# A change to a kernel

A Trainium2 kernel in Tile for eight cores. Each change is traced through the code before it is run; then its result is given, and at the end why.

## The inputs

From the reference program:

~~~python
kernel_name = 'mk_adaln_ffn_d1_seqx_r4_35b4e8'
~~~

The reference program's inputs, by name, type and shape, before any split over the cores:

~~~text
x: bfloat16 [128, 64, 1024]
cond_128: bfloat16 [128, 128]
L0_cond_W0: bfloat16 [128, 128]
L0_cond_b0: bfloat16 [128]
L0_cond_W1: bfloat16 [128, 128]
L0_cond_b1: bfloat16 [128]
L0_cond_W2: bfloat16 [128, 8]
L0_cond_b2: bfloat16 [8]
L0_cond_weight: bfloat16 [8, 64, 64, 1]
L0_cond_bias_k: bfloat16 [8, 64]
L0_ffn_W_base: bfloat16 [1024, 1024]
L0_ffn_b_base: bfloat16 [1024]
L0_ffn_W_router: bfloat16 [8, 1024]
L0_ffn_A: bfloat16 [8, 16, 1024]
L0_ffn_B: bfloat16 [8, 1024, 16]
~~~

## The kernel

This version passes the check below.

~~~python
from concourse import mybir
from concourse.libnrt import CoreAddress, logical_to_physical_core_id
from concourse.replica_groups import get_dma_mask_from_physical
BF = mybir.dt.bfloat16
F32 = mybir.dt.float32
U32 = mybir.dt.uint32
ACT = mybir.ActivationFunctionType
ALU = mybir.AluOpType
E = mybir.EngineType
AX = mybir.AxisListType
NT = 8
def input_shard_spec():
    eight = ("core_a", "core_b", "hbm")
    return {
        "x": (eight, None, None),
        "cond_128": (eight, None),
        "L0_ffn_W_base": (None, eight),
        "L0_ffn_W_router": (None, eight),
        "L0_ffn_A": (None, None, eight),
        "L0_ffn_B": (eight, None, None),
    }
def kernel(tc, ins, outs):
    nc = tc.nc
    x, out = ins["x"], outs[0]
    V, S, P, T = nc.vector, nc.scalar, nc.gpsimd, nc.tensor
    with tc.sbuf_pool(name="const", bufs=1) as cp, tc.sbuf_pool(name="work", bufs=2) as wp, \
            tc.psum_pool(name="psum", bufs=1) as pp:
        def ct(shape, dt, name):
            return cp.tile(shape, dt, name=name)
        def ps(shape, dt, tag, bufs):
            return pp.tile(shape, dt, tag=tag, bufs=bufs, name=tag)
        cond = ct([16, 128], BF, "cond")
        W0 = ct([128, 128], BF, "W0")
        W1 = ct([128, 128], BF, "W1")
        W2 = ct([128, 8], BF, "W2")
        b0 = ct([128, 1], BF, "b0")
        b1 = ct([128, 1], BF, "b1")
        b2 = ct([1, 8], BF, "b2")
        wk = ct([128, 4, 64], BF, "wk")
        bk = ct([8, 64], BF, "bk")
        bb = ct([128, 1024], BF, "bb")
        An = ct([128, 128], BF, "An")
        Rn = ct([8, 128], BF, "Rn")
        Bn = ct([128, 8, 16], BF, "Bn")
        Wn = ct([128, 2, 512], BF, "Wn")
        xt = [ct([128, 1024], BF, f"xt{i}") for i in range(NT)]
        sd = nc.sync.dma_start
        ad = nc.scalar.dma_start
        gd = nc.gpsimd.dma_start
        Wd = ins["L0_ffn_W_base"][:].rearrange("(c p j) k -> c p (j k)", c=2, p=128)
        def xload(t):
            sd(out=xt[t][:], in_=x[2 * t:2 * t + 2].rearrange("b i d -> (b i) d"))
        ident = ct([128, 128], BF, "ident")
        P.memset(ident[:], 1.0)
        P.affine_select(out=ident[:], in_=ident[:], pattern=[[-1, 128]], compare_op=ALU.is_equal,
                        fill=0.0, base=0, channel_multiplier=1)
        sd(out=cond[:], in_=ins["cond_128"][:, :])
        ad(out=W0[:], in_=ins["L0_cond_W0"][:, :])
        sd(out=Wn[:, 0], in_=Wd[0])
        ad(out=b0[:], in_=ins["L0_cond_b0"][:].unsqueeze(1))
        gd(out=An[:], in_=ins["L0_ffn_A"][:].rearrange("e r d -> (e r) d"))
        gd(out=Rn[:], in_=ins["L0_ffn_W_router"][:, :])
        sd(out=b1[:], in_=ins["L0_cond_b1"][:].unsqueeze(1))
        ad(out=W1[:], in_=ins["L0_cond_W1"][:, :])
        sd(out=W2[:], in_=ins["L0_cond_W2"][:, :])
        sd(out=Wn[:, 1], in_=Wd[1])
        gd(out=b2[:], in_=ins["L0_cond_b2"][:].unsqueeze(0))
        gd(out=wk[:], in_=ins["L0_cond_weight"][:].rearrange("k (g s) i c -> g k s (i c)", g=16))
        gd(out=bk[:], in_=ins["L0_cond_bias_k"][:, :])
        xload(0)
        sd(out=Bn[:], in_=ins["L0_ffn_B"][:].rearrange("e (p j) r -> (e p) j r", p=128))
        sd(out=bb[:], in_=ins["L0_ffn_b_base"][:].unsqueeze(0).to_broadcast([128, 1024]))
        for t in range(1, NT):
            xload(t)
        gmask = ct([128, 16], BF, "gmask")
        P.memset(gmask[:], 1.0)
        P.affine_select(out=gmask[:], in_=gmask[:], pattern=[[-8, 16]], compare_op=ALU.is_ge,
                        fill=0.0, base=0, channel_multiplier=1)
        P.affine_select(out=gmask[:], in_=gmask[:], pattern=[[8, 16]], compare_op=ALU.is_ge,
                        fill=0.0, base=7, channel_multiplier=-1)
        iota = ct([128, 8], F32, "iota")
        P.iota(iota[:], pattern=[[1, 8]], base=0, channel_multiplier=0,
               allow_small_or_imprecise_dtypes=True)
        ones = ct([8, 128], BF, "ones")
        V.memset(ones[:], 1.0)
        warm = ct([1, 1], F32, "warm")
        S.activation(warm[:], ones[0:1, 0:1], ACT.Gelu)
        wm = [ct([128, 648], BF, "wm0"), ct([128, 512], BF, "wm1")]
        WA = [ct([128, 8, 648], BF, "WA0"), ct([128, 8, 512], BF, "WA1")]
        bm = ct([16, 1024], BF, "bm")
        BT = ct([128, 1024], BF, "BT")
        recv = [ct([128, 7, 1024], BF, f"recv{t}") for t in range(NT)]
        bd = ct([128, NT, 64], BF, "bd")
        agb = ct([128, 16, 64], F32, "agb")
        zT, hw, hT, xb, op = {}, {}, {}, {}, {}
        osb = xt
        shared = [r[:] for r in recv] + [WA[0][:], WA[1][:], BT[:]]
        with tc.collective(replica_groups=[list(range(8))], shared_outs=shared, sems=19) as cc:
            cT = ps([128, 16], BF, "h", 1)
            T.transpose(cT[:], cond[:], ident[:16, :16])
            condT = ct([128, 16], BF, "condT")
            V.tensor_copy(condT[:], cT[:])
            h1p = ps([128, 16], F32, "h", 1)
            T.matmul(h1p[:], W0[:], condT[:], start=True, stop=True)
            h1 = ct([128, 16], BF, "h1")
            S.activation(h1[:], h1p[:], ACT.Gelu, bias=b0[:])
            def wtrans(c):
                tp = ps([128, 4, 128], BF, "o", 4)
                for j in range(4):
                    T.transpose(tp[:, j], Wn[:, c, j * 128:(j + 1) * 128], ident[:])
                V.tensor_copy(wm[c][:, :512].rearrange("k (p j) -> k p j", j=4),
                              tp[:].rearrange("k j p -> k p j"))
            wtrans(0)
            h2p = ps([128, 16], F32, "h", 1)
            T.matmul(h2p[:], W1[:], h1[:], start=True, stop=True)
            h2 = ct([128, 16], BF, "h2")
            S.activation(h2[:], h2p[:], ACT.Gelu, bias=b1[:])
            tp = ps([128, 136], BF, "o", 4)
            T.transpose(tp[:, :128], An[:], ident[:])
            T.transpose(tp[:, 128:], Rn[:], ident[:8, :8])
            V.tensor_copy(wm[0][:, 512:], tp[:])
            cc.remote_dma_broadcast_einops(WA[0][:], wm[0][:], remote_sem=cc.sems[0], repeat="R p f -> S p R f")
            lp = ps([16, 8], F32, "h", 1)
            T.matmul(lp[:], ones[0:1, :16], b2[:], start=True, stop=False)
            T.matmul(lp[:], h2[:], W2[:], start=False, stop=True)
            nm = ct([16, 1], F32, "nm")
            V.tensor_reduce(nm[:], lp[:], AX.X, ALU.max)
            dl = ct([16, 8], F32, "dl")
            V.tensor_scalar(dl[:], lp[:], nm[:], None, ALU.subtract)
            th = ct([16, 8], F32, "th")
            S.activation(th[:], dl[:], ACT.Tanh, scale=0.5)
            den = ct([16, 8], F32, "den")
            V.tensor_scalar(den[:], th[:], -1.0, 1.0, ALU.mult, ALU.add)
            V.reciprocal(den[:], den[:])
            ex = ct([16, 8], F32, "ex")
            sm = ct([16, 1], F32, "sm")
            V.scalar_tensor_tensor(ex[:], th[:], 1.0, den[:], ALU.add, ALU.mult, accum_out=sm[:])
            V.reciprocal(sm[:], sm[:])
            attr = ct([16, 16, 8], BF, "attr")
            V.tensor_scalar(attr[:], ex[:].unsqueeze(1).to_broadcast([16, 16, 8]), sm[:], None, ALU.mult)
            aT = ps([128, 16], F32, "h", 1)
            T.matmul(aT[:], attr[:].rearrange("b g k -> b (g k)"), ident[:16, :16], start=True, stop=True)
            attbd = ct([128, 16, 16], BF, "attbd")
            abk = ct([8, 16, 64], BF, "abk")
            def blend(lo, hi):
                n = hi - lo
                V.tensor_tensor(attbd[:, :, 2 * lo:2 * hi],
                                aT[:, 2 * lo:2 * hi].unsqueeze(1).to_broadcast([128, 16, 2 * n]),
                                gmask[:].unsqueeze(2).to_broadcast([128, 16, 2 * n]), ALU.mult)
                bp = ps([128, 4, 16, n], F32, "ht", 1)
                for s in range(4):
                    for h in range(2):
                        T.matmul(bp[h * 64:h * 64 + 64, s], wk[:, s],
                                 attbd[:].rearrange("p g (j h) -> p h g j", h=2)[:, h, :, lo:hi],
                                 start=True, stop=True)
                V.tensor_copy(bd[:, lo:hi].rearrange("p j (g s) -> p s g j", s=4), bp[:])
            def aggbias(lo, hi):
                n = hi - lo
                V.tensor_tensor(abk[:, 2 * lo:2 * hi], aT[:8, 2 * lo:2 * hi].unsqueeze(2).to_broadcast([8, 2 * n, 64]),
                                bk[:].unsqueeze(1).to_broadcast([8, 2 * n, 64]), ALU.mult)
                for a in range(2 * lo, 2 * hi, 8):
                    b = min(a + 8, 2 * hi)
                    gp = ps([128, b - a, 64], F32, "z", 2)
                    T.matmul(gp[:], ones[:], abk[:, a:b], start=True, stop=True)
                    S.copy(agb[:, a:b], gp[:])
            def conv(t):
                zT[t] = wp.tile([128, 8, 2, 64], BF, tag="zT", bufs=3, name="zT")
                zp = [ps([128, 8, 64], F32, "z", 2) for _ in range(2)]
                for k in range(8):
                    for b in range(2):
                        r = slice(b * 64, b * 64 + 64)
                        T.matmul(zp[b][:, k], xt[t][r, k * 128:(k + 1) * 128], bd[r, t], start=True, stop=True)
                for b in range(2):
                    V.tensor_tensor(zT[t][:, :, b], zp[b][:],
                                    agb[:, 2 * t + b].unsqueeze(1).to_broadcast([128, 8, 64]), ALU.add)
            def zk(t, k):
                return zT[t][:, k].rearrange("p b o -> p (b o)")
            def hpart(t):
                hp = ps([128, 136], F32, "h", 1)
                for k in range(8):
                    T.matmul(hp[:], zk(t, k), WA[0][:, k, 512:], start=(k == 0), stop=(k == 7))
                lg = hp[:, 128:136]
                mx = wp.tile([128, 8], F32, tag="mx", name="mx")
                V.max(mx[:], lg)
                ix = wp.tile([128, 8], U32, tag="ix", name="ix")
                V.max_index(ix[:], mx[:], lg)
                dd = wp.tile([128, 1], F32, tag="dd", name="dd")
                V.tensor_tensor(dd[:], mx[:, 0:1], mx[:, 1:2], ALU.subtract)
                tt = wp.tile([128, 1], F32, tag="tt", name="tt")
                S.activation(tt[:], dd[:], ACT.Tanh, scale=0.5)
                ixf = wp.tile([128, 2], F32, tag="ixf", name="ixf")
                V.tensor_copy(ixf[:], ix[:, :2])
                o2 = wp.tile([128, 8], F32, tag="o2", name="o2")
                V.tensor_scalar(o2[:], iota[:], ixf[:, 1:2], None, ALU.is_equal)
                su = wp.tile([128, 8], F32, tag="su", name="su")
                V.scalar_tensor_tensor(su[:], iota[:], ixf[:, 0:1], o2[:], ALU.is_equal, ALU.add)
                di = wp.tile([128, 8], F32, tag="di", name="di")
                V.scalar_tensor_tensor(di[:], iota[:], ixf[:, 0:1], o2[:], ALU.is_equal, ALU.subtract)
                c = wp.tile([128, 8], F32, tag="c", name="c")
                V.scalar_tensor_tensor(c[:], di[:], tt[:], su[:], ALU.mult, ALU.add)
                hw[t] = wp.tile([128, 8, 16], BF, tag="hw", name="hw")
                V.tensor_tensor(hw[t][:], hp[:, :128].rearrange("p (e r) -> p e r", r=16),
                                c[:].unsqueeze(2).to_broadcast([128, 8, 16]), ALU.mult)
            def hwT(t):
                htp = ps([128, 128], BF, "ht", 1)
                T.transpose(htp[:], hw[t][:].rearrange("p e r -> p (e r)"), ident[:])
                hT[t] = wp.tile([128, 128], BF, tag="hT", name="hT")
                S.copy(hT[t][:], htp[:])
            def xbias(t):
                xb[t] = wp.tile([128, 1024], F32, tag="xb", bufs=2, name="xb")
                P.tensor_tensor(xb[t][:], xt[t][:], bb[:], ALU.add)
            def main(t, c):
                op[t, c] = ps([128, 512], F32, "o", 4)
                for k in range(8):
                    T.matmul(op[t, c][:], zk(t, k), WA[c][:, k, :512], start=(k == 0), stop=False)
            def fin(t, c):
                s = slice(c * 512, (c + 1) * 512)
                T.matmul(op[t, c][:], hT[t][:], BT[:, s], start=False, stop=True)
                V.tensor_tensor(osb[t][:, s], op[t, c][:], xb[t][:, s], ALU.add)
            of = out[:].rearrange("(r c b) i d -> r c (b i) d", r=8, c=NT)
            wave = 3
            def send(t, c):
                nonlocal wave
                s = slice(c * 512, c * 512 + 512)
                for arm in tc.SwitchCoreId([E.Pool, E.SP], n=128):
                    rank = arm.logical % 8
                    root = arm.logical - rank
                    root_ph = logical_to_physical_core_id(root, 0)
                    if rank == 0:
                        tot = sum(bin(get_dma_mask_from_physical(
                            logical_to_physical_core_id(root + q, 0), root_ph)).count("1") for q in range(1, 8))
                        cc.wait_inc(cc.sems[wave], tot, acquire=[recv[t][:, :, s]])
                        sd(out=of[0, t][:, s], in_=osb[t][:, s])
                        sd(out=of[1:8, t][:, :, s].rearrange("r p d -> p r d"), in_=recv[t][:, :, s])
                    else:
                        dst = CoreAddress.from_physical(root_ph)
                        cc.remote_dma(recv[t][:, rank - 1, s], osb[t][:, s], remote_sem=cc.sems[wave],
                                      pid=dst.pnc, routing_id=dst.rid,
                                      dma_engine_mask=get_dma_mask_from_physical(arm.pa.phys, root_ph))
                wave += 1
            blend(0, 2)
            aggbias(0, 2)
            wtrans(1)
            cc.remote_dma_broadcast_einops(WA[1][:], wm[1][:], remote_sem=cc.sems[1], repeat="R p f -> S p R f")
            xbias(0)
            conv(0)
            tp = ps([16, 8, 128], BF, "o", 4)
            for j in range(8):
                T.transpose(tp[:, j], Bn[:, j], ident[:])
            S.copy(bm[:].rearrange("q (p j) -> q p j", j=8), tp[:].rearrange("q j p -> q p j"))
            cc.remote_dma_broadcast_einops(BT[:], bm[:], remote_sem=cc.sems[2], repeat="R q f -> S (R q) f")
            cc.wait_inc(cc.sems[0], 16, acquire=[WA[0][:]])
            hpart(0)
            main(0, 0)
            blend(2, NT)
            aggbias(2, NT)
            conv(1)
            hwT(0)
            cc.wait_inc(cc.sems[2], 16, acquire=[BT[:]])
            fin(0, 0)
            send(0, 0)
            hpart(1)
            xbias(1)
            cc.wait_inc(cc.sems[1], 16, acquire=[WA[1][:]])
            main(0, 1)
            fin(0, 1)
            send(0, 1)
            for t in range(1, NT):
                if t + 1 < NT:
                    conv(t + 1)
                    xbias(t + 1)
                hwT(t)
                main(t, 0)
                fin(t, 0)
                send(t, 0)
                if t + 1 < NT:
                    hpart(t + 1)
                main(t, 1)
                fin(t, 1)
                send(t, 1)
~~~

## The check

Each version is built for the chip and then run in the instruction-level simulator with its race detector on. The run must end, and the outputs must be finite and agree with the reference within bounds. A version can fail by a data race, a semaphore race, a deadlock, NaN or inf, wrong values, a read of memory that it has not written, or a refusal by the build. The simulator fills memory that was never written with NaN and refuses most reads of bytes that still belong to an earlier tile. Tile gives a tile its slot at its first write; tiles of one tag take their slots in the order in which the code first writes them, while other ready work may be reordered; a deadlock over slots is found when the kernel is built. The race detector takes semaphore waits and drains, with what follows from them, as order. Queue order serves between TensorE's matmuls and transposes, except in the row-tile case below; on another engine it does not order a compute instruction's write after an earlier compute instruction's read, whatever the distance. It also counts as data races, when nothing orders them, two engines on one PSUM bank and 32-partition quadrant, reads included; two matmuls from different row tiles of one tiling mode into one bank and quadrant; and two Pool instructions in which different Q7 cores both read or both write the same 16 partitions, the cores being counted from each operand's start partition. A wait on an engine's compute instruction covers its earlier compute instructions. Most reads of SBUF or PSUM bytes last written under another tensor's name are refused, padding included.

## Change 1, to the kernel above

~~~diff
--- before.py
+++ after.py
@@ -1,3 +1,4 @@
+from contextlib import ExitStack
 from concourse import mybir
 from concourse.libnrt import CoreAddress, logical_to_physical_core_id
 from concourse.replica_groups import get_dma_mask_from_physical
@@ -24,7 +25,7 @@
     x, out = ins["x"], outs[0]
     V, S, P, T = nc.vector, nc.scalar, nc.gpsimd, nc.tensor
     with tc.sbuf_pool(name="const", bufs=1) as cp, tc.sbuf_pool(name="work", bufs=2) as wp, \
-            tc.psum_pool(name="psum", bufs=1) as pp:
+            tc.psum_pool(name="psum", bufs=1) as pp, ExitStack() as order:
         def ct(shape, dt, name):
             return cp.tile(shape, dt, name=name)
         def ps(shape, dt, tag, bufs):
@@ -39,6 +40,7 @@
         wk = ct([128, 4, 64], BF, "wk")
         bk = ct([8, 64], BF, "bk")
         bb = ct([128, 1024], BF, "bb")
+        brow = ct([1, 1024], BF, "brow")
         An = ct([128, 128], BF, "An")
         Rn = ct([8, 128], BF, "Rn")
         Bn = ct([128, 8, 16], BF, "Bn")
@@ -49,42 +51,11 @@
         gd = nc.gpsimd.dma_start
         Wd = ins["L0_ffn_W_base"][:].rearrange("(c p j) k -> c p (j k)", c=2, p=128)
         def xload(t):
-            sd(out=xt[t][:], in_=x[2 * t:2 * t + 2].rearrange("b i d -> (b i) d"))
-        ident = ct([128, 128], BF, "ident")
-        P.memset(ident[:], 1.0)
-        P.affine_select(out=ident[:], in_=ident[:], pattern=[[-1, 128]], compare_op=ALU.is_equal,
-                        fill=0.0, base=0, channel_multiplier=1)
-        sd(out=cond[:], in_=ins["cond_128"][:, :])
-        ad(out=W0[:], in_=ins["L0_cond_W0"][:, :])
-        sd(out=Wn[:, 0], in_=Wd[0])
-        ad(out=b0[:], in_=ins["L0_cond_b0"][:].unsqueeze(1))
-        gd(out=An[:], in_=ins["L0_ffn_A"][:].rearrange("e r d -> (e r) d"))
-        gd(out=Rn[:], in_=ins["L0_ffn_W_router"][:, :])
-        sd(out=b1[:], in_=ins["L0_cond_b1"][:].unsqueeze(1))
-        ad(out=W1[:], in_=ins["L0_cond_W1"][:, :])
-        sd(out=W2[:], in_=ins["L0_cond_W2"][:, :])
-        sd(out=Wn[:, 1], in_=Wd[1])
-        gd(out=b2[:], in_=ins["L0_cond_b2"][:].unsqueeze(0))
-        gd(out=wk[:], in_=ins["L0_cond_weight"][:].rearrange("k (g s) i c -> g k s (i c)", g=16))
-        gd(out=bk[:], in_=ins["L0_cond_bias_k"][:, :])
-        xload(0)
-        sd(out=Bn[:], in_=ins["L0_ffn_B"][:].rearrange("e (p j) r -> (e p) j r", p=128))
-        sd(out=bb[:], in_=ins["L0_ffn_b_base"][:].unsqueeze(0).to_broadcast([128, 1024]))
-        for t in range(1, NT):
-            xload(t)
-        gmask = ct([128, 16], BF, "gmask")
-        P.memset(gmask[:], 1.0)
-        P.affine_select(out=gmask[:], in_=gmask[:], pattern=[[-8, 16]], compare_op=ALU.is_ge,
-                        fill=0.0, base=0, channel_multiplier=1)
-        P.affine_select(out=gmask[:], in_=gmask[:], pattern=[[8, 16]], compare_op=ALU.is_ge,
-                        fill=0.0, base=7, channel_multiplier=-1)
-        iota = ct([128, 8], F32, "iota")
-        P.iota(iota[:], pattern=[[1, 8]], base=0, channel_multiplier=0,
-               allow_small_or_imprecise_dtypes=True)
-        ones = ct([8, 128], BF, "ones")
-        V.memset(ones[:], 1.0)
-        warm = ct([1, 1], F32, "warm")
-        S.activation(warm[:], ones[0:1, 0:1], ACT.Gelu)
+            return sd(out=xt[t][:], in_=x[2 * t:2 * t + 2].rearrange("b i d -> (b i) d"))
+        def after(inst, earlier):
+            tc.add_manual_dep(inst.ins, earlier.ins.name,
+                              mybir.DependencyInfo(mybir.DependencyClass.Sync, mybir.DependencyReason.DATA),
+                              reason="keeps the load behind the exchange")
         wm = [ct([128, 648], BF, "wm0"), ct([128, 512], BF, "wm1")]
         WA = [ct([128, 8, 648], BF, "WA0"), ct([128, 8, 512], BF, "WA1")]
         bm = ct([16, 1024], BF, "bm")
@@ -96,6 +67,40 @@
         osb = xt
         shared = [r[:] for r in recv] + [WA[0][:], WA[1][:], BT[:]]
         with tc.collective(replica_groups=[list(range(8))], shared_outs=shared, sems=19) as cc:
+            order.enter_context(tc.manual_schedule())
+            ident = ct([128, 128], BF, "ident")
+            V.memset(ident[:], 1.0)
+            ones = ct([8, 128], BF, "ones")
+            V.memset(ones[:], 1.0)
+            warm = ct([1, 1], F32, "warm")
+            S.activation(warm[:], ones[0:1, 0:1], ACT.Gelu)
+            gd(out=b2[:], in_=ins["L0_cond_b2"][:].unsqueeze(0))
+            P.affine_select(out=ident[:], in_=ident[:], pattern=[[-1, 128]], compare_op=ALU.is_equal,
+                            fill=0.0, base=0, channel_multiplier=1)
+            gd(out=Rn[:], in_=ins["L0_ffn_W_router"][:, :])
+            gd(out=wk[:], in_=ins["L0_cond_weight"][:].rearrange("k (g s) i c -> g k s (i c)", g=16))
+            gd(out=bk[:], in_=ins["L0_cond_bias_k"][:, :])
+            sd(out=cond[:], in_=ins["cond_128"][:, :])
+            sd(out=W0[:], in_=ins["L0_cond_W0"][:, :])
+            sd(out=b0[:], in_=ins["L0_cond_b0"][:].unsqueeze(1))
+            sd(out=Wn[:, 0], in_=Wd[0])
+            sd(out=W1[:], in_=ins["L0_cond_W1"][:, :])
+            sd(out=b1[:], in_=ins["L0_cond_b1"][:].unsqueeze(1))
+            sd(out=An[:], in_=ins["L0_ffn_A"][:].rearrange("e r d -> (e r) d"))
+            sd(out=W2[:], in_=ins["L0_cond_W2"][:, :])
+            sd(out=Bn[:], in_=ins["L0_ffn_B"][:].rearrange("e (p j) r -> (e p) j r", p=128))
+            xload(0)
+            sd(out=Wn[:, 1], in_=Wd[1])
+            sd(out=brow[:], in_=ins["L0_ffn_b_base"][:].unsqueeze(0))
+            gmask = ct([128, 16], BF, "gmask")
+            P.memset(gmask[:], 1.0)
+            P.affine_select(out=gmask[:], in_=gmask[:], pattern=[[-8, 16]], compare_op=ALU.is_ge,
+                            fill=0.0, base=0, channel_multiplier=1)
+            P.affine_select(out=gmask[:], in_=gmask[:], pattern=[[8, 16]], compare_op=ALU.is_ge,
+                            fill=0.0, base=7, channel_multiplier=-1)
+            iota = ct([128, 8], F32, "iota")
+            P.iota(iota[:], pattern=[[1, 8]], base=0, channel_multiplier=0,
+                   allow_small_or_imprecise_dtypes=True)
             cT = ps([128, 16], BF, "h", 1)
             T.transpose(cT[:], cond[:], ident[:16, :16])
             condT = ct([128, 16], BF, "condT")
@@ -108,9 +113,12 @@
                 tp = ps([128, 4, 128], BF, "o", 4)
                 for j in range(4):
                     T.transpose(tp[:, j], Wn[:, c, j * 128:(j + 1) * 128], ident[:])
-                V.tensor_copy(wm[c][:, :512].rearrange("k (p j) -> k p j", j=4),
-                              tp[:].rearrange("k j p -> k p j"))
-            wtrans(0)
+                dst = wm[c][:, :512].rearrange("k (p j) -> k p j", j=4)
+                src = tp[:].rearrange("k j p -> k p j")
+                S.copy(dst[:, :, :2], src[:, :, :2])
+                return V.tensor_copy(dst[:, :, 2:], src[:, :, 2:])
+            w0done = wtrans(0)
+            after(xload(1), w0done)
             h2p = ps([128, 16], F32, "h", 1)
             T.matmul(h2p[:], W1[:], h1[:], start=True, stop=True)
             h2 = ct([128, 16], BF, "h2")
@@ -127,8 +135,13 @@
             V.tensor_reduce(nm[:], lp[:], AX.X, ALU.max)
             dl = ct([16, 8], F32, "dl")
             V.tensor_scalar(dl[:], lp[:], nm[:], None, ALU.subtract)
+            bm_ps = ps([16, 8, 128], BF, "o", 4)
+            for j in range(8):
+                T.transpose(bm_ps[:, j], Bn[:, j], ident[:])
             th = ct([16, 8], F32, "th")
             S.activation(th[:], dl[:], ACT.Tanh, scale=0.5)
+            S.copy(bm[:].rearrange("q (p j) -> q p j", j=8), bm_ps[:].rearrange("q j p -> q p j"))
+            cc.remote_dma_broadcast_einops(BT[:], bm[:], remote_sem=cc.sems[2], repeat="R q f -> S (R q) f")
             den = ct([16, 8], F32, "den")
             V.tensor_scalar(den[:], th[:], -1.0, 1.0, ALU.mult, ALU.add)
             V.reciprocal(den[:], den[:])
@@ -140,9 +153,10 @@
             V.tensor_scalar(attr[:], ex[:].unsqueeze(1).to_broadcast([16, 16, 8]), sm[:], None, ALU.mult)
             aT = ps([128, 16], F32, "h", 1)
             T.matmul(aT[:], attr[:].rearrange("b g k -> b (g k)"), ident[:16, :16], start=True, stop=True)
+            aS = ct([128, 16], BF, "aS")
             attbd = ct([128, 16, 16], BF, "attbd")
             abk = ct([8, 16, 64], BF, "abk")
-            def blend(lo, hi):
+            def blend(lo, hi, aT):
                 n = hi - lo
                 V.tensor_tensor(attbd[:, :, 2 * lo:2 * hi],
                                 aT[:, 2 * lo:2 * hi].unsqueeze(1).to_broadcast([128, 16, 2 * n]),
@@ -154,7 +168,7 @@
                                  attbd[:].rearrange("p g (j h) -> p h g j", h=2)[:, h, :, lo:hi],
                                  start=True, stop=True)
                 V.tensor_copy(bd[:, lo:hi].rearrange("p j (g s) -> p s g j", s=4), bp[:])
-            def aggbias(lo, hi):
+            def aggbias(lo, hi, aT):
                 n = hi - lo
                 V.tensor_tensor(abk[:, 2 * lo:2 * hi], aT[:8, 2 * lo:2 * hi].unsqueeze(2).to_broadcast([8, 2 * n, 64]),
                                 bk[:].unsqueeze(1).to_broadcast([8, 2 * n, 64]), ALU.mult)
@@ -238,33 +252,36 @@
                                       pid=dst.pnc, routing_id=dst.rid,
                                       dma_engine_mask=get_dma_mask_from_physical(arm.pa.phys, root_ph))
                 wave += 1
-            blend(0, 2)
-            aggbias(0, 2)
-            wtrans(1)
+            blend(0, 2, aT)
+            aggbias(0, 2, aT)
+            S.copy(aS[:], aT[:])
+            w1done = wtrans(1)
             cc.remote_dma_broadcast_einops(WA[1][:], wm[1][:], remote_sem=cc.sems[1], repeat="R p f -> S p R f")
+            for t in range(2, NT):
+                after(xload(t), w1done)
+            conv(0)
+            cc.wait_inc(cc.sems[0], 16, acquire=[WA[0][:]])
+            for c in range(2):
+                gp = ps([128, 512], F32, "o", 4)
+                T.matmul(gp[:], ones[0:1, :], brow[:, c * 512:(c + 1) * 512], start=True, stop=True)
+                S.copy(bb[:, c * 512:(c + 1) * 512], gp[:])
             xbias(0)
-            conv(0)
-            tp = ps([16, 8, 128], BF, "o", 4)
-            for j in range(8):
-                T.transpose(tp[:, j], Bn[:, j], ident[:])
-            S.copy(bm[:].rearrange("q (p j) -> q p j", j=8), tp[:].rearrange("q j p -> q p j"))
-            cc.remote_dma_broadcast_einops(BT[:], bm[:], remote_sem=cc.sems[2], repeat="R q f -> S (R q) f")
-            cc.wait_inc(cc.sems[0], 16, acquire=[WA[0][:]])
             hpart(0)
             main(0, 0)
-            blend(2, NT)
-            aggbias(2, NT)
             conv(1)
             hwT(0)
             cc.wait_inc(cc.sems[2], 16, acquire=[BT[:]])
             fin(0, 0)
             send(0, 0)
+            cc.wait_inc(cc.sems[1], 16, acquire=[WA[1][:]])
+            xbias(1)
             hpart(1)
-            xbias(1)
-            cc.wait_inc(cc.sems[1], 16, acquire=[WA[1][:]])
             main(0, 1)
+            blend(2, NT, aS)
+            aggbias(2, NT, aS)
             fin(0, 1)
             send(0, 1)
+            order.close()
             for t in range(1, NT):
                 if t + 1 < NT:
                     conv(t + 1)
~~~

### Trace

1. Hunks in order. (a) Import of `ExitStack`. (b) `order` joins the outer `with`. (c) New SBUF tile `brow` [1, 1024] BF. (d) The load and constant block leaves its place; `xload` returns its instruction, and `after` adds a manual Sync edge. (e) Inside the collective, `tc.manual_schedule()` is entered and the loads and constants reappear; most `ad` and some `gd` loads move to `sd`, `ident` is filled by V, and `bb` loses its DMA. (f) `wtrans` splits its copy between S and V and returns the V half; `xload(1)` follows it. (g) The Bn transposes, `bm` and the BT broadcast (sems[2]) move up. (h) New `aS` [128, 16] BF; `blend` and `aggbias` take an `aT` argument. (i) The tail of the first phase is reordered: `bb` comes from K=1 matmuls in tag "o", `blend(2, NT, aS)` moves after `main(0, 1)`, then `order.close()`.

2. Does every moved load still precede its reader? cond, W0, b0, Wn[:,0], W1, b1, An, W2, Bn, xt0, Wn[:,1] and brow are all written by `sd` lines above the first transpose. b2, Rn, wk and bk are on `gd`. Every name of the old list is present except `bb`, which is written by `S.copy(bb[:, c * 512:(c + 1) * 512], gp[:])` for c=0 and c=1, covering columns 0..1023, before `xbias(0)`. xt1 is loaded after wtrans(0) and read by conv(1); xt2..xt7 are loaded after wtrans(1) and first read in the final loop. No reader is left without a writer.

3. `ident`: V memset, then Pool `affine_select` in place, then PE. These are tracked accesses of one tile on different engines, and Tile emits the semaphores. `gmask` keeps its three Pool instructions, each starting at partition 0, so each Q7 core handles its own partitions. `ones` is written by V before `warm` reads it.

4. Could `after` close a cycle? xload(1) on SP waits for the V copy of wtrans(0). That copy needs Wn[:,0] and ident; Wn[:,0] is issued earlier on SP. xload(2..7) wait for w1done, which needs Wn[:,1], also issued earlier on SP. xt1 is first needed by conv(1), after both. The direction of the edge follows the argument order; `inst.ins` is the load and the name is the copy, matching a load kept behind it. The printed lines do not show the helper's internals.

5. Does the split in `wtrans` collide in PSUM? `S.copy(dst[:, :, :2], src[:, :, :2])` and `V.tensor_copy(dst[:, :, 2:], src[:, :, 2:])` both read the same bank of `tp`, all quadrants. The Trainium skill says in its PSUM page that ScalarE and VectorE reads of one bank and quadrant collide even at disjoint columns. Nothing in the data orders two reads. Tile's bank tracker, however, serializes any same-bank pair of two engines within a tensor, and both operands are slices of the one tensor `tp`. So V waits for S. Manual ordering fixes the instruction order; dependencies are still recorded per instruction. The same tracker covers `S.copy(aS[:], aT[:])` against V's reads of `aT` in blend and aggbias. Destinations are disjoint: j=0,1 against j=2,3, and the broadcast reads all of `wm[c]`, so it depends on both writers.

6. Slots in tag "h" (1 buffer) under a fixed order: cT, h1p, h2p, lp, aT, hp(0), hp(1). With program order kept, hp(0) must not wait on a later reader of aT. The readers of aT are blend(0,2), aggbias(0,2) and the aS copy, all before `hpart(0)`; `blend(2, NT, aS)` and `aggbias(2, NT, aS)` read SBUF. So the slot is free. lp's readers are the reduce and the subtract, both before aT is written. hp(0)'s last reader is the hw[0] multiply, ahead of hpart(1).

7. Tag "o" (4 buffers): wtrans(0), An/Rn, bm_ps, wtrans(1) take slots 0..3; gp c=0 and c=1 take 0 and 1 after their copies; op[0,0] takes 2, op[0,1] takes 3. bm_ps was evacuated by the `bm` copy, and wtrans(1)'s bank by its two copies. The loop's op[1,0] then takes slot 0, free after the bb copy. bm_ps is 8*128*2 = 2048 bytes, one bank; gp is 512 fp32, one bank.

8. Tag "ht" (1): bp of blend(0,2), htp of hwT(0), bp of blend(2,8) at 4*16*6*4 = 1536 bytes, then htp of hwT(1). Each has its evacuation before the next first write. Tag "z" (2): gp(0..4), zp0/zp1 of conv(0), zp0/zp1 of conv(1), then gp for a=4..12 and a=12..16, then conv(2). Row tiles 0 and 64 in conv write separate tiles, so separate banks. Total banks are 1+4+1+2 = 8, as before.

9. Does conv(1) now read `bd` or `agb` too early, since blend(2, NT) moved later? conv(1) uses `bd[r, 1]` and `agb[:, 2]`, `agb[:, 3]`. blend(0,2) writes bd 0..1 and aggbias(0,2) writes agb 0..3. conv(2) runs in the loop after blend(2,8) and aggbias(2,8), which write bd 2..7 and agb 4..15. Covered.

10. Engine order for the late blend. PE: main(0,1), bp matmuls, gp matmuls, fin(0,1). V: hpart(1) ops, attbd, bd copy, abk, then the fin add. ACT copies gp into agb. bp waits for attbd, which does not wait for fin; gp waits for abk, after the bd copy. fin(0,1) needs hT[0], BT and op[0,1], all earlier. No engine waits for something queued behind it on another.

11. Cross-core order. All three broadcasts (sems 0, 2, 1) are issued before the first `wait_inc`. Rank 0 blocks in send(0,0) until its peers finish fin(0,0), whose inputs from rank 0 are WA0 and BT, already issued. WA1 is also issued already, so the later wait on sems[1] cannot hold up a peer. SP on rank 0 has all its xloads ahead of the send. Each wave keeps its own semaphore and counts are unchanged, so no wait can be met by another broadcast's increments.

12. Values. `attr` is BF and passes through an identity matmul, so aT holds bf16 values and aS is exact. The ones-times-brow product with K=1 gives exact bf16 values for `bb`. Legality: ScalarE reads of bf16 PSUM are allowed; PE writes fp32 gp; aS and gmask, like aS[:8] and bk, start at partition 0. Pool reads only SBUF in xbias. SBUF growth is about 2 KiB against roughly 185 KiB in use of 208, which leaves room.

13. After `order.close()`, the loop returns to ordinary scheduling. xbias(2) reuses xb slot 0 after the fin(0,1) add, already issued; hw, hT and zT rotate as before. `osb = xt` is overwritten by fin after xbias and conv have read it, tracked on the same tile.

14. Weighing: no certain fault was found. The riskiest access is the pair of S and V reads of one bank in `wtrans`, ordered because both slice one `tp` tile. The riskiest slot, "h" before hpart(0), is closed by `S.copy(aS[:], aT[:])`. What remains is the unseen behaviour of manual scheduling around the core switch. The forecast is a pass.

Verdict before the run: it passes the check (chance of passing: 80 in 100).

### Result

The version passed the check.

## Why change 1 passed

A near version deadlocked:

~~~text
concourse.bass_interp.DeadlockException: Deadlock detected!
Tile h_293 (needed by I-294, InstMatmult from kernel.py::194) is waiting for a slot of tag 'h' (without tag= or offset=, a tile's tag is its name) of pool 'psum' (bufs=1); all of that tag's slots are held by h_230.
If the tiles on a line above must be live at the same time, raise bufs= for their tag or give some of them another tag.
Core 0, ins I-295, InstMatmult from kernel.py::194 deadlocked waiting for instruction I-294, InstMatmult from kernel.py::194 to start in instruction I-295
[cut]
~~~

From that version to this one:

~~~diff
--- before.py
+++ after.py
@@ -154,7 +154,8 @@
             aT = ps([128, 16], F32, "h", 1)
             T.matmul(aT[:], attr[:].rearrange("b g k -> b (g k)"), ident[:16, :16], start=True, stop=True)
+            aS = ct([128, 16], BF, "aS")
             attbd = ct([128, 16, 16], BF, "attbd")
             abk = ct([8, 16, 64], BF, "abk")
-            def blend(lo, hi):
+            def blend(lo, hi, aT):
                 n = hi - lo
                 V.tensor_tensor(attbd[:, :, 2 * lo:2 * hi],
@@ -168,5 +169,5 @@
                                  start=True, stop=True)
                 V.tensor_copy(bd[:, lo:hi].rearrange("p j (g s) -> p s g j", s=4), bp[:])
-            def aggbias(lo, hi):
+            def aggbias(lo, hi, aT):
                 n = hi - lo
                 V.tensor_tensor(abk[:, 2 * lo:2 * hi], aT[:8, 2 * lo:2 * hi].unsqueeze(2).to_broadcast([8, 2 * n, 64]),
@@ -252,6 +253,7 @@
                                       dma_engine_mask=get_dma_mask_from_physical(arm.pa.phys, root_ph))
                 wave += 1
-            blend(0, 2)
-            aggbias(0, 2)
+            blend(0, 2, aT)
+            aggbias(0, 2, aT)
+            S.copy(aS[:], aT[:])
             w1done = wtrans(1)
             cc.remote_dma_broadcast_einops(WA[1][:], wm[1][:], remote_sem=cc.sems[1], repeat="R p f -> S p R f")
@@ -267,6 +269,4 @@
             hpart(0)
             main(0, 0)
-            blend(2, NT)
-            aggbias(2, NT)
             conv(1)
             hwT(0)
@@ -278,4 +278,6 @@
             hpart(1)
             main(0, 1)
+            blend(2, NT, aS)
+            aggbias(2, NT, aS)
             fin(0, 1)
             send(0, 1)
~~~

The tightest place is PSUM tag "h", which has one buffer. `aT` holds it, and `hpart(0)` needs it for `hp`. The slot can pass on only after every reader of `aT`.

The near version called `blend(2, NT)` and `aggbias(2, NT)`, both reading `aT`, after `hpart(0)` and `main(0, 0)`. Inside `tc.manual_schedule()` the written order apparently holds, so the first `hp` matmul waited for readers placed behind it. The message names tag 'h', bufs=1, h_293 waiting and h_230 holding. Counted on from the diff's hunk headers, line 194 is the `T.matmul` into `hp` in `hpart`, and the tile first written before the first `hp` in that tag is `aT`.

Here `S.copy(aS[:], aT[:])` stands before `hpart(0)`, and the late calls take `aS` in SBUF. The last PSUM readers of `aT` are therefore `blend(0, 2, aT)`, `aggbias(0, 2, aT)` and that copy, all ahead of `hp`. `aS` loses nothing, because `aT` holds bf16 `attr` values moved by an identity matmul.

The starting kernel also wrote `blend(2, NT)` after `hpart(0)`. It had no `manual_schedule`, so ready work could be moved ahead of the waiting matmul. The rule of first writes of one tag in code order comes from the check's text; the message shows the tag's one slot still held by the earlier tile. By the check's text a deadlock over slots is found when the kernel is built, so the near version's outputs were never compared.

On a chip. No chip run of this version is shown, and a pass in the simulator leaves that open.

The trace in hindsight. Step 6 decided it: it lists the "h" sequence and puts every PSUM reader of `aT` before `hpart(0)`. Two false spots did not matter. Step 1 says "most `ad` and some `gd` loads move to `sd`": all three `ad` loads (W0, b0, W1) move, and only one `gd` load, An. Step 11 says "Rank 0 blocks in send(0,0)": `cc.wait_inc` runs nothing and holds no engine by default; only the later store that reads the acquired `recv` slice waits, on SP, which issues it, so rank 0 as a whole is not stopped at that call. Steps 6 and 14 lean on unseen manual scheduling; the near deadlock supports fixed order there. Step 4 guesses the argument order of `add_manual_dep`; the pass shows no cycle but not the edge's direction.

To carry over. When a region is put under fixed manual order, list the first writes of each single-buffer tag and check that every reader of the old tile is written before the next one; a reader the scheduler used to move forward may have to be moved or given a copy, unless `bufs=` is raised for the tag or one of the tiles is given another tag.
